# A change to a kernel

A Trainium2 kernel in raw Bass for eight cores. Each change is traced through the code before it is run; then its result is given, and at the end why.

## The inputs

From the reference program:

~~~python
kernel_name = 'mk_seq_postln_d1_jaxref_1024_f1c22a'
~~~

The reference program's inputs, by name, type and shape, before any split over the cores:

~~~text
L0_attn_src: float32 [2, 8192, 1024]
L0_attn_ln1_g: float32 [1024]
L0_attn_ln1_b: float32 [1024]
L0_attn_ln2_g: float32 [1024]
L0_attn_ln2_b: float32 [1024]
L0_attn_W1: float32 [1024, 4096]
L0_attn_b1: float32 [4096]
L0_attn_W2: float32 [4096, 1024]
L0_attn_b2: float32 [1024]
L0_ffn_Wg: float32 [8, 1024]
L0_ffn_bg: float32 [8]
L0_ffn_w1: float32 [8, 2048, 1024]
L0_ffn_w2: float32 [8, 1024, 1024]
~~~

## The kernel

This version passes the check below. Parts that the changes do not touch are left out, as marked.

~~~python
import numpy as np
import ml_dtypes
import concourse.bass as bass
import concourse.mybir as mybir
from concourse.bass_utils import run_bass_kernel_spmd
F32 = mybir.dt.float32
BF16 = mybir.dt.bfloat16
I32 = mybir.dt.int32
U32 = mybir.dt.uint32
AF = mybir.ActivationFunctionType
ALU = mybir.AluOpType
AX = mybir.AxisListType
NCORES = 8
T = 2048
HALO = 256
TH = T + 2 * HALO
D = 1024
DC = 8
H = 16
S = 8192
DFF = 4096
NHC = DFF // 128
NT = T // 128
NKT = TH // 128
NB = NT // 2
E = 8
MDFF = 2048
LN_EPS = 1e-5
CAP = 640
CT = CAP // 128
CH = CAP // 2
NSLOT = E * CAP
ROW = 1088
BIG = 4096.0
W_CT = 512
# ... lines 36 to 41 stand in the diff
    def __init__(self, nc, name):
        self.h = nc.alloc_semaphore(name)
        self.n = 0
    def inc(self, instr, k=1):
        instr.then_inc(self.h, k)
        self.n += k
        return (self.h, self.n)
    def now(self):
        return (self.h, self.n)
class Bump:
    def __init__(self, lo, hi):
        self.at, self.hi = lo, hi
    def take(self, nbytes):
        o = (self.at + 31) // 32 * 32
        self.at = o + nbytes
        assert self.at <= self.hi, (self.at, self.hi)
        return o
class Builder:
# ... lines 60 to 62 left out
        self.te, self.ve, self.se, self.sy, self.ge = nc.tensor, nc.vector, nc.scalar, nc.sync, nc.gpsimd
# ... lines 64 to 73 left out
    def wait(self, eng, *toks):
        for tok in toks:
            if tok is None:
                continue
            h, n = tok
            key = (eng.engine, id(h))
            if self.seen.get(key, 0) >= n:
                continue
            self.seen[key] = n
            eng.wait_ge(h, n)
    def dram(self):
        nc = self.nc
        def ext(name, shape, dt=F32):
            return nc.dram_tensor(name, shape, dt, kind="ExternalInput").ap()
        self.d_srcTB = ext("srcTB", [NKT, 128, DC, 128])
        self.d_srcP = ext("srcP", [TH, D])
        self.d_w1 = ext("w1", [D, DFF])
        self.d_w2 = ext("w2", [DFF, D])
        self.d_b1T = ext("b1T", [128, NHC])
        self.d_rows = ext("rows", [5, D])
        self.d_bg = ext("bg", [1, E])
        self.d_wgT = ext("wgT", [D, E])
        self.d_mw1 = ext("mw1", [E, D, MDFF])
        self.d_mw2 = ext("mw2", [E, D, D])
        self.d_ident = ext("identm", [128, 128], BF16)
        self.d_tri = ext("tri", [128, 2, 128], BF16)
        self.d_sut = ext("sut", [128, 128], BF16)
        self.d_vones = ext("vones", [128, NKT], BF16)
        self.d_misc = ext("misc", [128, 48])
# ... lines 103 to 108 stand in the diff
        def at(name, shape, dt, off):
            return nc.alloc_sbuf_tensor_at(name, shape, dt, offset=off).ap()
        cb = Bump(SBUF_BASE, SBUF_BASE + 4352)
# ... lines 112 to 114 left out
        self.IDENT = con("ident_s", [128, 128], BF16)
        self.TRI = con("tri_s", [128, 2, 128], BF16)
        self.SUT = con("sut_s", [128, 128], BF16)
        self.ONESB = con("onesb_s", [128, 128], BF16)
        self.WG = con("wg_s", [128, DC, E], F32)
        self.WGC = con("wgc_s", [128, DC, 2 * E], BF16)
        self.BG = con("bg_s", [128, E], F32)
        self.B1T = con("b1t_s", [128, NHC], F32)
        self.MISC = con("misc_s", [128, 48], F32)
        self.VONES = con("vones_s", [128, NKT], BF16)
# ... lines 125 to 132 left out
        self.BASEC = con("basec_s", [128, E], F32)
# ... lines 134 to 158 left out
        W2O = W1O + 65536
        RO = W2O + 65536
        self.W1 = at("w1_s", [128, DC, DFF], BF16, W1O)
        self.W2 = at("w2_s", [128, NHC, D], BF16, W2O)
        nb = Bump(RO, SBUF_END)
        u01 = nb.take(2 * 4096)
        g1o = nb.take(4096)
# ... lines 166 to 181 stand in the diff
                  at("u2", [128, D], F32, u23), at("u3", [128, D], F32, u23 + 4096)]
# ... lines 183 to 194 stand in the diff
        self.W2E = [at(f"w2e{k}", [128, DC, D], BF16, W2O + 16384 * k) for k in range(2)]
        w = Bump(W2O + 32768, W2O + 65536)
        self.XT = [at(f"xt{k}", [128, DC, CAP], BF16, w.take(DC * CAP * 2)) for k in range(2)]
# ... lines 198 to 212 left out
        self.PS = nc.alloc_psum_tensor("ps", [128, 8, 512], F32).ap()
        self.PSB = self.PS.bitcast(BF16)
    def sems(self):
# ... lines 216 to 224 stand in the diff
        self.cG1 = Ctr(nc, "c_g1")
        self.cG2 = Ctr(nc, "c_g2")
        self.cU = [Ctr(nc, f"c_u{k}") for k in range(4)]
        self.cAC = [Ctr(nc, f"c_ac{k}") for k in range(4)]
        self.cSB = [Ctr(nc, f"c_sb{k}") for k in range(2)]
        self.cXI = Ctr(nc, "c_xi")
        self.cSC = [Ctr(nc, f"c_sc{k}") for k in range(2)]
        self.cE1 = [Ctr(nc, f"c_e1{k}") for k in range(2)]
        self.cE2 = [Ctr(nc, f"c_e2{k}") for k in range(2)]
        self.cXG = [Ctr(nc, f"c_xg{k}") for k in range(2)]
        self.cGA = [Ctr(nc, f"c_ga{k}") for k in range(8)]
        self.cGS = [Ctr(nc, f"c_gs{k}") for k in range(8)]
        self.cOS = [Ctr(nc, f"c_os{k}") for k in range(3)]
    def preload_set(self, name):
        from concourse.hw_specs import get_activation_tables
        names = list(get_activation_tables(self.nc.m.arch).keys())
        self.se.add_instruction(mybir.InstLoadActFuncSet(
            name=self.nc.get_next_instruction_name(), act_func_set_id=names.index(name),
            ins=[], outs=[]))
    def stats(self, k, src):
        ve, sV = self.ve, self.sV
        ve.bn_stats(self.ST[k][:, 0:6], src[:, 0:512])
        self.wait(ve, sV.inc(ve.bn_stats(self.ST[k][:, 6:12], src[:, 512:1024])))
        self.wait(ve, sV.inc(ve.bn_aggr(self.MV[k], self.ST[k])))
        return sV.inc(ve.tensor_scalar_add(self.VE[k], self.MV[k][:, 1:2], LN_EPS))
# ... lines 250 to 318 stand in the diff
        t = self.sT.inc(te.matmul(self.PS[:, 0, :], self.SRCB[0:64, 2, 0, :], self.SRCB[0:64, 0:4, 0, :],
# ... lines 320 to 330 left out
        self.v_negm = self.sV.inc(ve.tensor_scalar(self.NEGM, self.PS[:, 1, 0:1], -1.0, 24.0, ALU.mult, ALU.add))
    def attention(self):
        te, ve, se, sy, ge = self.te, self.ve, self.se, self.sy, self.ge
        sT, sV, sS = self.sT, self.sV, self.sS
        PS, ES = self.PS, self.ES
# ... lines 336 to 341 stand in the diff
            i, hp = divmod(n, 8)
            b0 = 3 * (n % 2)
            if hp == 0:
                self.wait(te, *(self.k_tok[i + j] for j in range(5)))
# ... lines 346 to 359 left out
        def ex(n):
            b0 = 3 * (n % 2)
            self.wait(se, t_qk[n])
            if n >= 4:
                self.wait(se, t_pv[n - 4])
            src = bass.AP(PS.tensor, PS.offset + 512 * b0, [[4096, 128], [896, 2], [1, 640]])
# ... lines 366 to 374 left out
        def pv(n):
            i, hp = divmod(n, 8)
            g = group(n)
            bank = 6 + g % 2
            if hp == 0:
                self.wait(te, *(self.vt_tok[i + j] for j in range(5)))
            if hp % 3 == 0 and g >= 2:
                self.wait(te, v_ev[g - 2])
            self.wait(te, v_mk[n])
            mm = None
            for hf in range(2):
                c0 = 65 * (2 * (hp % 3) + hf)
                for j in range(5):
                    mm = te.matmul(PS[:, bank, c0:c0 + 65],
                                   ES[:, n % 4, 640 * hf + 128 * j:640 * hf + 128 * j + 128],
# ... lines 390 to 395 stand in the diff
                return
            g = group(n)
            bank, k = 6 + g % 2, g % 2
            h0 = 6 * (hp // 3)
            nh = 6 if hp != 7 else 4
            p = PS[:, bank, 0:65 * nh].rearrange("p (h c) -> p h c", c=65)
            self.wait(ve, t_pv[n])
            self.wait(ve, sV.inc(ve.reciprocal(self.RD[k][:, 0:nh], p[:, :, 64])))
# ... lines 404 to 419 stand in the diff
                ex(n)
            if 0 <= n - 1 < NU:
# ... lines 422 to 424 left out
            if 0 <= n - 4 < NU:
# ... lines 426 to 436 stand in the diff
    def load_u(self, t, *free):
        sy = self.sy
        self.wait(sy, self.ys_tok[t], *free)
        self.u_tok[t] = self.cU[t % 4].inc(sy.dma_start(out=self.U[t % 4], in_=self.d_y[128 * t:128 * t + 128, :]), 16)
    def load_sb(self, t, *free):
        sy, ge = self.sy, self.ge
        self.wait(sy, *free)
        self.sbl_tok[t] = self.cSB[t % 2].inc(
            sy.dma_start(out=self.SB[t % 2], in_=self.d_srcP[HALO + 128 * t:HALO + 128 * t + 128, :]), 16)
    def add_sb(self, t):
        ge = self.ge
        self.wait(ge, self.sbl_tok[t], self.g2_tok)
        self.p_sb[t] = self.sP.inc(ge.tensor_add(self.SB[t % 2], self.SB[t % 2], self.B2L))
    def prep_stats(self, t):
        self.wait(self.ve, self.u_tok[t])
        k = t % 2
        self.p_r1[t] = self.rstd(k, self.stats(k, self.U[t % 4]))
    def prep_affine(self, t):
        ve, se, ge, sV = self.ve, self.se, self.ge, self.sV
        k, u = t % 2, self.U[t % 4]
        self.wait(ve, self.g1_tok)
# ... lines 458 to 469 stand in the diff
        mm = None
# ... lines 471 to 474 left out
    def prep_ut(self, t, *free):
        se = self.se
        self.t_ut[t] = self.transpose8(self.UBF, self.s_ub[t])
        self.wait(se, self.t_ut[t], *free)
        c = 128 * (t % 2)
        self.x_bank3 = self.s_ut[t] = self.sS.inc(
            se.copy(self.UT[:, :, c:c + 128], self.PSB[:, 3, :].rearrange("p (c n) -> p c n", c=DC)))
    def post(self, t):
# ... lines 483 to 489 stand in the diff
        self.wait(ve, sV.inc(ve.scalar_tensor_tensor(u, u, self.MV[k][:, 0:1], self.G2, ALU.subtract, ALU.mult)))
        self.wait(ve, p, self.p_sb[t])
        self.v_sb[t] = sV.inc(ve.scalar_tensor_tensor(u, u, self.RS[k], self.SB[t % 2], ALU.mult, ALU.add))
        self.wait(ve, self.v_sb[t])
        p = self.rstd(k, self.stats(k, u))
        self.wait(ve, p)
# ... lines 496 to 516 stand in the diff
            se.copy(self.HT, self.PSB[:, 3, :].rearrange("p (c n) -> p c n", c=DC)))
    def gate_lo(self, t):
        te, se = self.te, self.se
        self.wait(te, self.s_ht[t], self.v_cum.get(t - 1))
        mm = None
        for dc in range(DC):
            mm = te.matmul(self.PS[:, 2, 0:16], self.HT[:, dc, :], self.WGC[:, dc, :], start=(dc == 0), stop=False)
        t_h = self.sT.inc(mm)
        self.t_lo[t] = tok = self.transpose8(self.LO, self.v_lo[t])
        self.wait(se, tok, t_h)
        self.x_bank3 = self.s_lt[t] = self.sS.inc(
            se.copy(self.HT, self.PSB[:, 3, :].rearrange("p (c n) -> p c n", c=DC)))
    def gate_mm(self, t):
        te, ve, se, sV = self.te, self.ve, self.se, self.sV
        g, PS = self.G, self.PS
        self.wait(te, self.s_lt[t])
        mm = None
        for dc in range(DC):
            mm = te.matmul(PS[:, 2, 0:8], self.HT[:, dc, :], self.WGC[:, dc, 0:8], start=False, stop=(dc == DC - 1))
        self.t_glo[t] = self.sT.inc(mm)
        w = lambda ins: self.wait(ve, sV.inc(ins))
        iota = self.MISC[:, 0:16].rearrange("p (a e) -> p a e", a=2)
        self.wait(ve, self.t_glo[t])
# ... lines 540 to 545 left out
        s_ex = self.sS.inc(se.activation(g["ex"], g["df"], AF.Exp))
        w(ve.max_index(g["ix"], g["srt"], g["lg"]))
# ... lines 548 to 563 stand in the diff
        self.wait(ve, s_ex)
        w(ve.tensor_scalar_add(g["df"], g["ex"], 1.0))
        w(ve.reciprocal(g["w"][:, 0:1], g["df"]))
        w(ve.tensor_mul(g["w"][:, 1:2], g["ex"], g["w"][:, 0:1]))
# ... lines 568 to 580 stand in the diff
                out=self.d_xg, out_offset=bass.IndirectOffsetOnAxis(ap=self.SI[t % 2][:, a:a + 1], axis=0),
                in_=hii, in_offset=None, bounds_check=self.r_slot, oob_is_err=False), 16)
# ... lines 583 to 627 stand in the diff
                bank = n % 2
# ... lines 629 to 634 left out
                t1 = sT.inc(mm)
# ... lines 636 to 697 stand in the diff
        v_fl = sV.inc(ve.tensor_scalar(self.FLAG, g["df"], float(CAP), None, ALU.is_gt))
        for eng in (te, ve, se, sy, ge):
            self.wait(eng, v_fl)
        over = nc.values_load(self.FLAG[0:1, 0:1], min_val=0, max_val=1, skip_runtime_bounds_check_because="written as 0 or 1 by is_gt")
        with nc.If(over > 0):
            saved = dict(self.seen)
            self.dense()
# ... lines 705 to 728 stand in the diff
                out=self.XGI[e % 2],
# ... lines 730 to 738 left out
        na = nb = 0
        def transposes(e, t):
# ... lines 741 to 743 left out
            bank = 4 + 2 * r
# ... lines 745 to 747 left out
            if t == 0 and e >= 2:
                self.wait(te, t_w1[e - 2])
            mm = None
            for dc in range(DC):
# ... lines 752 to 760 stand in the diff
        for t in range(CT):
            transposes(0, t)
        s_sg, v_a = {}, {}
# ... lines 764 to 771 stand in the diff
                self.wait(ge, p0, xg_tok[e])
                if e >= 1:
                    self.wait(ge, *(gs_tok[CT * (e - 1) + x] for x in range(CT)))
                if gi >= 8:
                    self.wait(ge, gs_tok[gi - 8], v_o[gi - 8])
                ga_tok[gi] = self.cGA[sl].inc(ge.indirect_dma_start(
# ... lines 778 to 783 stand in the diff
                ra, rb = na % 2, nb % 2
                na += 1
# ... lines 786 to 807 left out
                if j == 0 and e >= 1:
                    self.wait(ve, t_w2[e - 1, CT - 1])
                v_a[n] = sV.inc(ve.tensor_mul(self.AB[:, j, :].rearrange("p (x n) -> p x n", x=2),
                                              self.SG[n % 2].rearrange("p (x n) -> p x n", x=2),
# ... lines 812 to 817 stand in the diff
                sl = gi % 8
                ra = na % 2
# ... lines 820 to 832 left out
                self.wait(ve, t_w2[e, t], ga_tok[gi])
# ... lines 834 to 844 left out
                def finish(gi=gi, sl=sl, q=q, p_r=p_r, k=k, t=t, e=e):
                    o = gi % 3
                    self.wait(ve, p_r, os_tok.get(gi - 3))
# ... lines 848 to 850 left out
                    os_tok[gi] = self.cOS[o].inc(ge.indirect_dma_start(
# ... lines 852 to 862 stand in the diff
            self.wait(ge, c.now())
        for c in self.cGS:
            self.wait(ge, c.now())
    def dense(self):
        nc = self.nc
        te, ve, se, sy, ge = self.te, self.ve, self.se, self.sy, self.ge
        fT, fV, fS, fP = (Ctr(nc, "f_" + x) for x in "tvsp")
        fD, fO = Ctr(nc, "f_d"), Ctr(nc, "f_o")
        PS, PSB = self.PS, self.PSB
        end_b = (self.t_f1end, self.t_f2end, self.v_cum[NT - 1], self.s_lt[NT - 1],
                 *(self.sc_tok[t] for t in (NT - 2, NT - 1)),
# ... lines 874 to 879 stand in the diff
            rows = self.d_acc[512 * c:512 * c + 512, :].rearrange("(t p) n -> p t n", p=128)
            self.wait(ge, t_end, v_end, o_tok)
            fD.inc(ge.dma_start(out=self.FX, in_=rows), 16)
            self.wait(ge, fD.now())
            d_x = fD.inc(ge.dma_start(out=self.FY, in_=rows), 16)
            self.wait(te, d_x)
            for t in range(4):
                if t:
                    self.wait(te, fS.now())
# ... lines 889 to 895 left out
            self.wait(te, fS.now())
            for e in range(E):
                self.wait(ge, t_end, v_end, d_x)
                fD.inc(ge.dma_start(out=W1E, in_=self.d_mw1[e].rearrange("(c p) n -> p c n", p=128)), 16)
                self.wait(ge, fD.now())
                d_w = fD.inc(ge.dma_start(out=W2E, in_=self.d_mw2[e].rearrange("(c p) n -> p c n", p=128)), 16)
                self.wait(te, d_w, v_end)
                for j in range(DC):
                    if j:
                        self.wait(te, fV.now())
# ... lines 906 to 912 left out
                    if j:
                        self.wait(se, fV.now())
# ... lines 915 to 917 left out
                self.wait(te, fV.now())
                for t in range(4):
                    if t:
                        self.wait(te, fV.now())
# ... lines 922 to 933 left out
            for t in range(4):
# ... lines 935 to 942 left out
                self.wait(sy, v_end)
                o_tok = fO.inc(sy.dma_start(out=self.d_out[512 * c + 128 * t:512 * c + 128 * t + 128, :], in_=self.FO), 16)
        self.wait(sy, o_tok)
# ... lines 946 to 950 left out
def make_inputs(core, X):
    bf = ml_dtypes.bfloat16
    b, t0 = core // 4, 2048 * (core % 4)
    src = np.asarray(X["L0_attn_src"][b], np.float32)
    pad = np.zeros((TH, D), np.float32)
    lo, hi = max(0, t0 - HALO), min(S, t0 + T + HALO)
# ... lines 957 to 960 left out
    k = np.arange(128)[:, None]
    q = np.arange(128)[None, :]
# ... lines 963 to 968 stand in the diff
# ... lines 969 to 995 left out
~~~

## The check

Each version is built for the chip and then run in the instruction-level simulator with its race detector on. The run must end, and the outputs must be finite and agree with the reference within bounds. A version can fail by a data race, a semaphore race, a deadlock, NaN or inf, wrong values, a read of memory that it has not written, or a refusal by the build. The simulator fills memory that was never written with NaN and refuses most reads of bytes that still belong to an earlier tile. The race detector takes semaphore waits and drains, with what follows from them, as order. Queue order serves between TensorE's matmuls and transposes, except in the row-tile case below; on another engine it does not order a compute instruction's write after an earlier compute instruction's read, whatever the distance. It also counts as data races, when nothing orders them, two engines on one PSUM bank and 32-partition quadrant, reads included; two matmuls from different row tiles of one tiling mode into one bank and quadrant; and two Pool instructions in which different Q7 cores both read or both write the same 16 partitions, the cores being counted from each operand's start partition. A wait on an engine's compute instruction covers its earlier compute instructions. Most reads of SBUF or PSUM bytes last written under another tensor's name are refused, padding included.

## Change 1, to the kernel above

~~~diff
--- before.py
+++ after.py
@@ -36,6 +36,7 @@
 W_F = 520
 W_S = 528
 W_T = 536
+PRE = (0, 1, 2, 4, 6)
 SBUF_BASE = 16512
 SBUF_END = 229376 - 64
 class Ctr:
@@ -103,6 +104,8 @@
         self.d_out = nc.dram_tensor("out", [T, D], F32, kind="ExternalOutput").ap()
         self.d_y = nc.dram_tensor("y_d", [T, D], F32, kind="Internal").ap()
         self.d_acc = nc.dram_tensor("acc_d", [T, D], F32, kind="Internal").ap()
+        self.d_pw1 = nc.dram_tensor("pw1_d", [len(PRE), 128, DC, MDFF], BF16, kind="Internal").ap()
+        self.d_pw2 = nc.dram_tensor("pw2_d", [len(PRE), 128, DC, D], BF16, kind="Internal").ap()
         self.d_xg = nc.dram_tensor("xg_d", [NSLOT, ROW // 2], I32, kind="Internal").ap()
     def sbuf(self):
         nc = self.nc
@@ -166,16 +169,17 @@
         b1o = nb.take(4096)
         self.G1 = at("g1_s", [128, D], F32, g1o)
         self.B1 = at("b1_s", [128, D], F32, b1o)
+        self.UBF = at("ubf", [128, D], BF16, nb.take(2048))
         RA = nb.at
         a = Bump(RA, SBUF_END)
         self.SRCB = at("srcb", [128, 7, DC, 128], BF16, a.take(7 * 2048))
         self.VTOK = at("vtok", [128, 7, H, 65], BF16, a.take(7 * 2080))
-        self.VST = at("vst", [128, 2, D], BF16, a.take(2 * 2048))
-        self.ES = at("es", [128, 4, 1280], BF16, a.take(4 * 2560))
-        self.Y = at("ya", [128, 3, D], F32, a.take(3 * 4096))
-        self.TMP = at("tmpa", [128, 2, 384], F32, a.take(2 * 1536))
-        self.ONESF = at("onesf_s", [1, 128], F32, W2O)
-        self.IDENTF = at("identf_s", [128, 128], F32, W2O + 512)
+        self.SF = at("sf", [128, 6, D], F32, a.take(6 * 4096))
+        x = Bump(W2O + 49152, W2O + 65536)
+        self.ES = at("es", [128, 4, 1280], BF16, x.take(4 * 2560))
+        self.TMP = at("tmpa", [128, 2, 384], F32, x.take(2 * 1536))
+        self.ONESF = at("onesf_s", [1, 128], F32, x.take(512))
+        self.IDENTF = at("identf_s", [128, 128], F32, x.take(512))
         b = Bump(RA, SBUF_END)
         u23 = b.take(2 * 4096)
         self.U = [at("u0", [128, D], F32, u01), at("u1", [128, D], F32, u01 + 4096),
@@ -183,12 +187,12 @@
         self.HQ = at("hq", [128, NHC, 256], BF16, b.take(16384))
         self.UT = at("ut", [128, DC, 256], BF16, b.take(4096))
         self.G2 = at("g2_s", [128, D], F32, b.take(4096))
-        self.B2 = at("b2_s", [128, D], F32, b.take(4096))
+        self.B2F = at("b2f_s", [3, D], F32, u23 + 4096)
+        self.B2R = at("b2r_s", [3, D], BF16, b.take(2048))
         self.B2L = at("b2l_s", [128, D], F32, b.take(4096))
         self.SB = [at(f"sb{k}", [128, D], F32, b.take(4096)) for k in range(2)]
         self.HII = [at(f"hi{k}", [128, ROW // 2], I32, b.take(ROW * 2)) for k in range(2)]
         self.HI = [x.bitcast(BF16) for x in self.HII]
-        self.UBF = at("ubf", [128, D], BF16, b.take(2048))
         self.LO = at("lo", [128, D], BF16, b.take(2048))
         self.HT = at("ht", [128, DC, 128], BF16, b.take(2048))
         self.W1E = [at(f"w1e{k}", [128, DC, MDFF], BF16, W1O + 32768 * k) for k in range(2)]
@@ -216,9 +220,11 @@
         nc = self.nc
         self.sT, self.sV, self.sS, self.sP = (Ctr(nc, "s_" + x) for x in "tvsp")
         self.cC = Ctr(nc, "c_const")
+        self.cI = Ctr(nc, "c_ident")
+        self.cB2 = Ctr(nc, "c_b2")
+        self.cPW = [Ctr(nc, f"c_pw{k}") for k in range(len(PRE))]
+        self.cSF = [Ctr(nc, f"c_sf{k}") for k in range(6)]
         self.cK = [Ctr(nc, f"c_k{k}") for k in range(7)]
-        self.cV = [Ctr(nc, f"c_v{k}") for k in range(2)]
-        self.cYL = [Ctr(nc, f"c_yl{k}") for k in range(3)]
         self.cYS = [Ctr(nc, f"c_ys{k}") for k in range(3)]
         self.cW1 = Ctr(nc, "c_w1")
         self.cW2 = Ctr(nc, "c_w2")
@@ -250,69 +256,54 @@
     def rstd(self, k, v_ve):
         self.wait(self.ge, v_ve)
         return self.sP.inc(self.ge.tensor_tensor(self.RS[k], self.VE[k], self.MH, ALU.pow))
-    def load_key_tile(self, kt, *free):
+    def load_key(self, kt, *free):
         ge = self.ge
         self.wait(ge, *free)
         self.k_tok[kt] = self.cK[kt % 7].inc(ge.dma_start(out=self.SRCB[:, kt % 7], in_=self.d_srcTB[kt]), 16)
-        if kt >= 2:
-            self.wait(ge, self.vt_tok[kt - 2])
-        self.vs_tok[kt] = self.cV[kt % 2].inc(
-            ge.dma_start(out=self.VST[:, kt % 2], in_=self.d_srcP[128 * kt:128 * kt + 128, :]), 16)
-    def build_v(self, kt):
+    def load_sf(self, kt, *free):
+        sy = self.sy
+        self.wait(sy, *free)
+        self.sf_tok[kt] = self.cSF[kt % 6].inc(
+            sy.dma_start(out=self.SF[:, kt % 6], in_=self.d_srcP[128 * kt:128 * kt + 128, :]), 16)
+    def build_v(self, kt, *free):
         ge, sl = self.ge, kt % 7
-        self.wait(ge, self.vs_tok[kt], self.v_const)
+        self.wait(ge, *free)
+        self.wait(ge, self.sf_tok[kt], self.v_const)
         ge.tensor_copy(self.VTOK[:, sl, :, 64:65], self.VONES[:, kt:kt + 1].unsqueeze(1).broadcast_to([128, H, 1]))
         self.vt_tok[kt] = self.sP.inc(ge.tensor_copy(
-            self.VTOK[:, sl, :, 0:64], self.VST[:, kt % 2].rearrange("p (h d) -> p h d", h=H)))
+            self.VTOK[:, sl, :, 0:64], self.SF[:, kt % 6].rearrange("p (h d) -> p h d", h=H)))
     def load_w(self, i):
         if i < 8:
             r = self.d_w1.rearrange("(c p) n -> p c n", p=128)
             self.w1_tok = self.cW1.inc(self.ge.dma_start(out=self.W1[:, i, :], in_=r[:, i, :]), 16)
         else:
             j = 4 * (i - 8)
-            if i == 8:
-                self.wait(self.ge, self.v_negm)
             r = self.d_w2.rearrange("(c p) n -> p c n", p=128)
             self.w2_tok = self.cW2.inc(self.ge.dma_start(out=self.W2[:, j:j + 4, :], in_=r[:, j:j + 4, :]), 16)
-    def load_y(self, i, *free):
-        self.wait(self.sy, *free)
-        self.y_tok[i] = self.cYL[i % 3].inc(self.sy.dma_start(
-            out=self.Y[:, i % 3], in_=self.d_srcP[HALO + 128 * i:HALO + 128 * i + 128, :]), 16)
     def prologue(self):
         te, ve, se, sy, ge = self.te, self.ve, self.se, self.sy, self.ge
-        self.k_tok, self.vs_tok, self.vt_tok, self.y_tok = {}, {}, {}, {}
-        c = self.cC
-        for out, in_ in ((self.IDENT, self.d_ident), (self.VONES, self.d_vones), (self.TRI, self.d_tri),
-                         (self.SUT, self.d_sut), (self.B1T, self.d_b1T), (self.MISC, self.d_misc),
-                         (self.WG, self.d_wgT.rearrange("(c p) e -> p c e", p=128)),
-                         (self.BG, self.d_bg.broadcast_to([128, E]))):
-            self.v_const = c.inc(sy.dma_start(out=out, in_=in_), 16)
-        for i in range(3):
-            self.load_y(i)
-        self.cG1.inc(sy.dma_start(out=self.G1, in_=self.d_rows[0:1, :].broadcast_to([128, D])), 16)
-        self.g1_tok = self.cG1.inc(sy.dma_start(out=self.B1, in_=self.d_rows[1:2, :].broadcast_to([128, D])), 16)
+        self.k_tok, self.sf_tok, self.vt_tok = {}, {}, {}
         for kt in (2, 0, 1, 3, 4):
-            self.k_tok[kt] = self.cK[kt].inc(ge.dma_start(out=self.SRCB[:, kt], in_=self.d_srcTB[kt]), 16)
-        for kt in range(5):
-            if kt >= 2:
-                self.wait(ge, self.vt_tok[kt - 2])
-            self.vs_tok[kt] = self.cV[kt % 2].inc(
-                ge.dma_start(out=self.VST[:, kt % 2], in_=self.d_srcP[128 * kt:128 * kt + 128, :]), 16)
-            if kt >= 1:
-                self.build_v(kt - 1)
-        self.build_v(4)
-        self.load_key_tile(5)
-        self.load_key_tile(6)
+            self.load_key(kt)
+        v_ident = self.cI.inc(sy.dma_start(out=self.IDENT, in_=self.d_ident), 16)
+        self.cC.inc(sy.dma_start(out=self.VONES, in_=self.d_vones), 16)
+        self.v_const = self.cC.inc(sy.dma_start(out=self.TRI, in_=self.d_tri), 16)
+        for kt in range(6):
+            self.load_sf(kt)
+        for kt in range(3):
+            self.build_v(kt)
+        self.load_key(5)
+        for kt in range(3, 5):
+            self.build_v(kt)
+        self.load_key(6)
+        for kt in (6, 7):
+            self.load_sf(kt, self.vt_tok[kt - 6])
         ve.memset(self.ONESF, 1.0)
         ve.memset(self.ONESB, 1.0)
         ve.memset(self.MH, -0.5)
         ve.memzero(self.CZ)
         ve.memset(self.CO, 1.0)
-        self.wait(ve, self.v_const)
-        ve.tensor_copy(self.BASEC, self.MISC[:, 24:32])
-        self.wait(ve, self.sV.inc(ve.tensor_copy(self.WGC[:, :, 0:E], self.WG)))
-        self.sV.inc(ve.scalar_tensor_tensor(self.WGC[:, :, E:2 * E], self.WGC[:, :, 0:E], -1.0, self.WG,
-                                            ALU.mult, ALU.add))
+        self.wait(ve, v_ident)
         v_id = self.sV.inc(ve.tensor_copy(self.IDENTF, self.IDENT))
         self.preload_set("exp_and_others")
         self.wait(te, *(self.k_tok[k] for k in (0, 1, 2, 3)))
@@ -336,6 +327,7 @@
         NU = NT * 8
         t_qk, t_pv, s_ex, v_mk, v_ev = {}, {}, {}, {}, {}
         self.wait(se, self.v_negm)
+        self.wait(ve, self.v_const)
         self.wait(te, self.v_negm)
         tri = self.TRI.unsqueeze(1).broadcast_to([128, 2, 2, 128])
         def qk(n):
@@ -390,6 +382,13 @@
                                    self.VTOK[:, (i + j) % 7, 2 * hp + hf, :],
                                    start=(j == 0), stop=(j == 4))
             t_pv[n] = sT.inc(mm)
+        def load_consts():
+            for out, in_ in ((self.SUT, self.d_sut), (self.B1T, self.d_b1T), (self.MISC, self.d_misc),
+                             (self.WG, self.d_wgT.rearrange("(c p) e -> p c e", p=128)),
+                             (self.BG, self.d_bg.broadcast_to([128, E]))):
+                self.c2_tok = self.cG1.inc(sy.dma_start(out=out, in_=in_), 16)
+            self.cG1.inc(sy.dma_start(out=self.G1, in_=self.d_rows[0:1, :].broadcast_to([128, D])), 16)
+            self.g1_tok = self.cG1.inc(sy.dma_start(out=self.B1, in_=self.d_rows[1:2, :].broadcast_to([128, D])), 16)
         def evict(n):
             i, hp = divmod(n, 8)
             if hp not in (2, 5, 7):
@@ -404,16 +403,21 @@
             tmp = self.TMP[:, k, 0:64 * nh].rearrange("p (h c) -> p h c", c=64)
             v_ev[g] = sV.inc(ve.tensor_mul(tmp, p[:, :, 0:64],
                                            self.RD[k][:, 0:nh].unsqueeze(2).broadcast_to([128, nh, 64])))
-            self.wait(ve, v_ev[g], self.y_tok[i])
-            y = self.Y[:, i % 3, 64 * h0:64 * (h0 + nh)]
+            self.wait(ve, v_ev[g], self.sf_tok[i + 2], self.vt_tok[i + 2])
+            y = self.SF[:, (i + 2) % 6, 64 * h0:64 * (h0 + nh)]
             v = sV.inc(ve.tensor_add(y, y, self.TMP[:, k, 0:64 * nh]))
             if hp == 7:
                 self.wait(sy, v)
                 self.ys_tok[i] = self.cYS[i % 3].inc(
-                    sy.dma_start(out=self.d_y[128 * i:128 * i + 128, :], in_=self.Y[:, i % 3]), 16)
-                if i + 3 < NT:
-                    self.load_y(i + 3, self.ys_tok[i])
+                    sy.dma_start(out=self.d_y[128 * i:128 * i + 128, :], in_=self.SF[:, (i + 2) % 6]), 16)
+                if i == 0:
+                    load_consts()
+                if i + 8 < NKT:
+                    self.load_sf(i + 8, self.ys_tok[i])
+                if i in (3, 4):
+                    self.load_u(i - 3)
         self.ys_tok = {}
+        self.u_tok, self.p_r1, self.v_u = {}, {}, {}
         for n in range(NU + 4):
             if n < NU:
                 qk(n)
@@ -426,11 +430,19 @@
                 evict(n - 4)
             if n % 8 == 3 and n < NU:
                 i = n // 8
-                self.load_w(i)
                 if i + 5 < NKT:
-                    self.build_v(i + 5)
+                    self.build_v(i + 5, t_pv[8 * (i - 1) - 1] if i >= 2 else None)
                 if i >= 1 and i + 6 < NKT:
-                    self.load_key_tile(i + 6, t_pv[8 * i - 1])
+                    self.load_key(i + 6, t_qk[8 * i - 1])
+                if i < 12:
+                    self.load_w(i)
+                elif i >= 14:
+                    self.load_w(i - 2)
+            if n == NU - 12:
+                self.prep_stats(0)
+                self.prep_stats(1)
+            if n in (NU - 8, NU - 4):
+                self.prep_affine((n - NU + 8) // 4)
         self.t_attn = t_pv[NU - 1]
         self.s_attn = s_ex[NU - 1]
         self.v_attn = sV.now()
@@ -458,12 +470,10 @@
         self.wait(ve, sV.inc(ve.scalar_tensor_tensor(u, u, self.MV[k][:, 0:1], self.G1, ALU.subtract, ALU.mult)))
         self.wait(ve, self.p_r1[t])
         self.v_u[t] = sV.inc(ve.scalar_tensor_tensor(u, u, self.RS[k], self.B1, ALU.mult, ALU.add))
+    def prep_cast(self, t):
+        se = self.se
         self.wait(se, self.v_u[t], self.t_ut.get(t - 1))
-        self.s_ub[t] = self.sS.inc(se.copy(self.UBF, u))
-    def prep_res(self, t):
-        ge = self.ge
-        self.wait(ge, self.s_ub[t], self.g2_tok)
-        self.p_ur[t] = self.sP.inc(ge.tensor_add(self.U[t % 4], self.U[t % 4], self.B2))
+        self.s_ub[t] = self.sS.inc(se.copy(self.UBF, self.U[t % 4]))
     def transpose8(self, src, *toks):
         te = self.te
         self.wait(te, *toks, self.x_bank3)
@@ -483,7 +493,7 @@
         ve, se, sy, sV = self.ve, self.se, self.sy, self.sV
         k, u = 2 + t % 2, self.U[t % 4]
         b = 4 + 2 * (t % 2)
-        self.wait(ve, self.t_f2[t], self.p_ur[t])
+        self.wait(ve, self.t_f2[t], self.s_ub[t])
         self.v_f2[t] = sV.inc(ve.tensor_add(u, u, self.PS[:, b:b + 2, :].rearrange("p b n -> p (b n)")))
         self.wait(ve, self.v_f2[t])
         p = self.rstd(k, self.stats(k, u))
@@ -496,21 +506,19 @@
         self.v_x1[t] = sV.inc(ve.tensor_scalar(u, u, self.MV[k][:, 0:1], self.RS[k], ALU.subtract, ALU.mult))
         self.wait(sy, self.v_x1[t])
         self.ac_tok[t] = self.cAC[t % 4].inc(sy.dma_start(out=self.d_acc[128 * t:128 * t + 128, :], in_=u), 16)
-        self.wait(se, self.v_x1[t], self.sc_tok.get(t - 2), self.xi_tok)
-        self.s_hi[t] = self.sS.inc(se.copy(self.HI[t % 2][:, 0:D], u))
-        if t % 2 == 0:
-            self.low(t)
         if t + 2 < NT:
             self.load_sb(t + 2, self.v_sb[t])
             self.add_sb(t + 2)
+    def hi_cast(self, t):
+        se = self.se
+        self.wait(se, self.v_x1[t], self.sc_tok.get(t - 2), self.xi_tok if t % 2 else None)
+        self.s_hi[t] = self.sS.inc(se.copy(self.HI[t % 2][:, 0:D], self.U[t % 4]))
     def low(self, t):
         ve = self.ve
         self.wait(ve, self.s_hi[t], self.t_lo.get(t - 1))
         self.v_lo[t] = self.sV.inc(ve.tensor_sub(self.LO, self.U[t % 4], self.HI[t % 2][:, 0:D]))
     def gate_hi(self, t):
         se = self.se
-        if t % 2:
-            self.low(t)
         tok = self.transpose8(self.HI[t % 2], self.s_hi[t])
         self.wait(se, tok, self.t_glo.get(t - 1))
         self.x_bank3 = self.s_ht[t] = self.sS.inc(
@@ -548,16 +556,12 @@
         w(ve.tensor_copy(g["ixf"], g["ix"][:, 0:2]))
         w(ve.tensor_tensor(g["oh"], iota, g["ixf"].unsqueeze(2).broadcast_to([128, 2, E]), ALU.is_equal))
         v_ind = sV.inc(ve.tensor_add(g["ind"], g["oh"][:, 0, :], g["oh"][:, 1, :]))
-        self.wait(te, v_ind)
-        te.matmul(PS[:, 2, 16:24], self.SUT, g["ind"], start=True, stop=True)
-        t_c = self.sT.inc(te.matmul(PS[:, 2, 24:32], self.ONESB, g["ind"], start=False, stop=True,
-                                    skip_group_check=True))
         sV.inc(ve.tensor_tensor(g["mm"][:, 0:1], g["ixf"][:, 0:1], g["ixf"][:, 1:2], ALU.min))
         w(ve.tensor_tensor(g["mm"][:, 1:2], g["ixf"][:, 0:1], g["ixf"][:, 1:2], ALU.max))
         w(ve.tensor_tensor(g["ohm"], iota, g["mm"].unsqueeze(2).broadcast_to([128, 2, E]), ALU.is_equal))
         hii = self.HII[t % 2]
         hif = hii.bitcast(F32)
-        self.wait(ve, self.sc_tok.get(t - 2), self.xi_tok)
+        self.wait(ve, self.sc_tok.get(t - 2), self.xi_tok if t % 2 else self.v_hi0)
         sV.inc(ve.tensor_scalar(hii[:, W_F:W_F + 16].rearrange("p (a e) -> p a e", a=2), g["ohm"],
                                 self.MISC[:, 32 + t:33 + t], BIG, ALU.mult, ALU.add))
         sV.inc(ve.tensor_scalar(hii[:, W_T:W_T + 1], self.MISC[:, 32 + t:33 + t], BIG, None, ALU.add))
@@ -568,13 +572,22 @@
         w(ve.tensor_mul(g["ow"], g["oh"], g["w"].unsqueeze(2).broadcast_to([128, 2, E])))
         w(ve.tensor_add(self.CTALL[:, t, :], g["ow"][:, 0, :], g["ow"][:, 1, :]))
         sV.inc(ve.tensor_copy(hif[:, W_CT:W_CT + 8], self.CTALL[:, t, :]))
+        self.v_ind[t] = v_ind
+    def gate_cnt(self, t):
+        te, ve, ge, sV = self.te, self.ve, self.ge, self.sV
+        g, PS = self.G, self.PS
+        hii = self.HII[t % 2]
+        w = lambda ins: self.wait(ve, sV.inc(ins))
+        self.wait(te, self.v_ind[t])
+        te.matmul(PS[:, 2, 16:24], self.SUT, g["ind"], start=True, stop=True)
+        t_c = self.sT.inc(te.matmul(PS[:, 2, 24:32], self.ONESB, g["ind"], start=False, stop=True,
+                                    skip_group_check=True))
         self.wait(ve, t_c)
         w(ve.tensor_add(g["sl"], PS[:, 2, 16:24], self.BASEC))
         self.v_cum[t] = sV.inc(ve.tensor_add(self.BASEC, PS[:, 2, 24:32], self.BASEC))
         w(ve.tensor_mul(g["so"], g["oh"], g["sl"].unsqueeze(1).broadcast_to([128, 2, E])))
         w(ve.tensor_reduce(g["sf"], g["so"], AX.X, ALU.add))
         v_si = sV.inc(ve.tensor_copy(self.SI[t % 2], g["sf"]))
-        ge = self.ge
         self.wait(ge, v_si, self.s_hi[t], self.xi_tok)
         for a in range(2):
             self.sc_tok[t] = self.cSC[t % 2].inc(ge.indirect_dma_start(
@@ -583,45 +596,62 @@
     def ffn(self):
         te, ve, se, sy, ge = self.te, self.ve, self.se, self.sy, self.ge
         sT, sV, sS = self.sT, self.sV, self.sS
-        self.u_tok, self.sbl_tok, self.p_sb, self.p_r1, self.v_u, self.s_ub = {}, {}, {}, {}, {}, {}
-        self.p_ur, self.t_ut, self.s_ut, self.t_f2, self.v_f2, self.v_sb = {}, {}, {}, {}, {}, {}
-        self.v_x1, self.ac_tok, self.s_hi, self.v_lo, self.t_lo, self.s_ht = {}, {}, {}, {}, {}, {}
-        self.s_lt, self.t_glo, self.v_cum, self.sc_tok = {}, {}, {}, {}
+        self.sbl_tok, self.p_sb, self.s_ub, self.t_ut, self.s_ut, self.t_f2 = {}, {}, {}, {}, {}, {}
+        self.v_f2, self.v_sb, self.v_x1, self.ac_tok, self.s_hi, self.v_lo = {}, {}, {}, {}, {}, {}
+        self.t_lo, self.s_ht, self.s_lt, self.t_glo, self.v_ind, self.v_cum, self.sc_tok = {}, {}, {}, {}, {}, {}, {}
         self.x_bank3 = None
         after_a = (self.t_attn, self.s_attn, self.v_attn)
-        self.load_u(0)
-        self.load_u(1)
-        self.wait(sy, *after_a, *(self.ys_tok[i] for i in range(NT - 3, NT)))
-        for o, r in ((self.G2, 2), (self.B2L, 3), (self.B2, 4)):
+        last_ys = tuple(self.ys_tok[i] for i in range(NT - 6, NT))
+        for e in (te, se, sy, ge):
+            self.wait(e, *after_a)
+        for e in (ve, sy):
+            self.wait(e, *after_a, *last_ys)
+        self.load_w(14)
+        self.load_w(15)
+        self.cB2.inc(sy.dma_start(out=self.B2F, in_=self.d_rows[4:5, :].broadcast_to([3, D])), 16)
+        for o, r in ((self.G2, 2), (self.B2L, 3)):
             self.g2_tok = self.cG2.inc(sy.dma_start(out=o, in_=self.d_rows[r:r + 1, :].broadcast_to([128, D])), 16)
+        self.load_u(2)
         self.load_sb(0)
         self.load_sb(1)
-        self.wait(ve, *after_a, self.ys_tok[NT - 1], self.ys_tok[NT - 2], self.ys_tok[NT - 3])
-        hi1 = self.HII[1]
-        ve.memset(self.HII[0], 0)
-        sV.inc(ve.memset(hi1[:, 0:W_F], 0))
-        v_in = sV.inc(ve.memset(hi1[:, W_F:ROW // 2], int(BIG)))
-        self.xi_tok = None
-        self.wait(sy, v_in)
-        self.xi_tok = self.cXI.inc(sy.dma_start(
+        for t in (0, 1):
+            self.prep_cast(t)
+            self.prep_ut(t)
+        sV.inc(ve.memset(self.HII[0], 0))
+        self.v_hi0 = sV.now()
+        sV.inc(ve.memset(self.HII[1][:, 0:W_F], 0))
+        v_in = sV.inc(ve.memset(self.HII[1][:, W_F:ROW // 2], int(BIG)))
+        self.wait(ve, self.c2_tok)
+        ve.tensor_copy(self.BASEC, self.MISC[:, 24:32])
+        self.wait(ve, sV.inc(ve.tensor_copy(self.WGC[:, :, 0:E], self.WG)))
+        sV.inc(ve.scalar_tensor_tensor(self.WGC[:, :, E:2 * E], self.WGC[:, :, 0:E], -1.0, self.WG,
+                                       ALU.mult, ALU.add))
+        lo = self.LO[0:3, :]
+        self.wait(ve, self.cB2.now())
+        for k in range(3):
+            self.wait(ve, sV.inc(ve.tensor_copy(lo, self.B2F)))
+            m = self.MISC[0:3, 16 + k:17 + k]
+            if k == 0:
+                sV.inc(ve.tensor_scalar(self.B2R, lo, m, None, ALU.mult))
+            else:
+                sV.inc(ve.scalar_tensor_tensor(self.B2R, lo, m, self.B2R, ALU.mult, ALU.add))
+            self.wait(ve, sV.inc(ve.tensor_sub(self.B2F, self.B2F, lo)))
+        v_b2 = sV.now()
+        self.load_u(3, v_b2)
+        self.wait(se, v_in, self.c2_tok)
+        self.xi_tok = self.cXI.inc(se.dma_start(
             out=self.d_xg.rearrange("(t p) c -> p t c", p=128),
             in_=self.HII[1].unsqueeze(1).broadcast_to([128, NSLOT // 128, ROW // 2])), 16)
-        self.load_u(2)
-        self.load_u(3)
-        self.wait(se, *after_a)
-        self.wait(ge, *after_a)
-        for t in (0, 1):
-            self.prep_stats(t)
-        for t in (0, 1):
-            self.prep_affine(t)
-            self.prep_ut(t)
-            self.prep_res(t)
-            self.add_sb(t)
+        self.add_sb(0)
+        self.add_sb(1)
         self.wait(te, self.w1_tok)
+        precast = self.precast_list()
         s_h = {}
-        t_f1end = None
         for b in range(NB):
             ta, tb = 2 * b, 2 * b + 1
+            pa, pb = ta - 2, tb - 2
+            na, nb = ta + 2, tb + 2
+            more = b + 1 < NB
             self.wait(te, self.s_ut[ta], self.s_ut[tb])
             for hc in range(NHC):
                 n = b * NHC + hc
@@ -636,62 +666,117 @@
                 self.wait(se, t1)
                 s_h[n] = sS.inc(se.activation(self.HQ[:, hc, :], self.PS[:, bank, 0:256], AF.Relu,
                                               bias=self.B1T[:, hc:hc + 1]))
-                t_f1end = t1
+                self.t_f1end = t1
                 if b > 0:
                     if hc == 0:
-                        self.post(tb - 2)
+                        self.post(pb)
                     if hc == 1:
-                        self.gate_hi(ta - 2)
+                        self.gate_hi(pa)
                     if hc == 4:
-                        self.gate_lo(ta - 2)
+                        self.gate_lo(pa)
                     if hc == 7:
-                        self.gate_mm(ta - 2)
-                    if hc == 16:
-                        self.gate_hi(tb - 2)
-                    if hc == 19:
-                        self.gate_lo(tb - 2)
-                    if hc == 22:
-                        self.gate_mm(tb - 2)
-                if b + 1 < NB and hc == 24:
+                        self.gate_mm(pa)
+                    if hc == 12:
+                        self.gate_cnt(pa)
+                        self.hi_cast(pb)
+                        self.low(pb)
+                    if hc == 14:
+                        self.gate_hi(pb)
+                    if hc == 17:
+                        self.gate_lo(pb)
+                    if hc == 20:
+                        self.gate_mm(pb)
+                    if hc == 24:
+                        self.gate_cnt(pb)
+                    if hc == 4 and precast:
+                        precast.pop(0)()
+                if more and hc == 15:
                     if b > 0:
-                        self.load_u(ta + 2, self.ac_tok[ta - 2], self.s_hi[ta - 2], self.v_lo[ta - 2])
-                        self.load_u(tb + 2, self.ac_tok[tb - 2], self.s_hi[tb - 2], self.v_lo[tb - 2])
-                    self.prep_stats(ta + 2)
-                    self.prep_stats(tb + 2)
-                    self.prep_affine(ta + 2)
-            self.wait(te, self.w2_tok)
+                        self.load_u(na, self.ac_tok[pa], self.s_hi[pa], self.v_lo[pa])
+                        self.load_u(nb, self.ac_tok[pb], self.s_hi[pb], self.v_lo[pb])
+                if more and hc == 21:
+                    self.prep_stats(na)
+                    self.prep_affine(na)
+                if more and hc == 26:
+                    self.prep_stats(nb)
+                    self.prep_affine(nb)
+            self.wait(te, self.w2_tok, v_b2)
             for k, t in enumerate((ta, tb)):
                 if t >= 2:
                     self.wait(te, self.v_f2[t - 2])
+                if k == 1:
+                    self.post(ta)
+                for hf in range(2):
+                    te.matmul(self.PS[:, 4 + 2 * k + hf, :], self.ONESB[0:3, :], self.B2R[:, 512 * hf:512 * hf + 512],
+                              start=True, stop=False)
                 mm = None
                 for hc in range(NHC):
                     self.wait(te, s_h[b * NHC + hc])
                     for hf in range(2):
                         mm = te.matmul(self.PS[:, 4 + 2 * k + hf, :], self.HQ[:, hc, 128 * k:128 * k + 128],
-                                       self.W2[:, hc, 512 * hf:512 * hf + 512], start=(hc == 0), stop=(hc == NHC - 1))
-                    if b + 1 < NB and hc == 10:
-                        if k == 0:
-                            self.prep_ut(ta + 2, t_f1end)
-                            self.prep_res(ta + 2)
-                            self.prep_affine(tb + 2)
-                        else:
-                            self.prep_ut(tb + 2)
-                            self.prep_res(tb + 2)
+                                       self.W2[:, hc, 512 * hf:512 * hf + 512], start=False, stop=(hc == NHC - 1))
+                    if hc == 7:
+                        self.t_f2q = [sT.inc(mm)]
+                    if hc == 15:
+                        self.t_f2q.append(sT.inc(mm))
+                    if more and k == 0:
+                        if hc == 2:
+                            self.prep_cast(na)
+                        if hc == 8:
+                            self.prep_ut(na, self.t_f1end)
+                        if hc == 16:
+                            self.prep_cast(nb)
+                        if hc == 22:
+                            self.prep_ut(nb)
+                    if k == 1:
+                        if hc == 4 and precast:
+                            precast.pop(0)()
+                        if hc == 22:
+                            self.hi_cast(ta)
+                            self.low(ta)
+                        if not more and hc == 25:
+                            self.gate_hi(ta)
+                        if not more and hc == 28:
+                            self.gate_lo(ta)
                 self.t_f2[t] = sT.inc(mm)
-                if k == 0:
-                    self.post(ta)
-        self.post(NT - 1)
-        for t in (NT - 2, NT - 1):
-            self.gate_hi(t)
-            self.gate_lo(t)
-            self.gate_mm(t)
-        self.t_f1end, self.t_f2end = t_f1end, self.t_f2[NT - 1]
+        while precast:
+            precast.pop(0)()
+        ta, tb = NT - 2, NT - 1
+        self.post(tb)
+        self.gate_mm(ta)
+        self.gate_cnt(ta)
+        self.hi_cast(tb)
+        self.low(tb)
+        self.gate_hi(tb)
+        self.gate_lo(tb)
+        self.gate_mm(tb)
+        self.gate_cnt(tb)
+        self.t_f2end = self.t_f2[NT - 1]
+    def precast_list(self):
+        ge = self.ge
+        def part(x, w, lo, hi):
+            def go():
+                src, dst = ((self.d_mw1, self.d_pw1), (self.d_mw2, self.d_pw2))[w]
+                self.pw_tok[x] = self.cPW[x].inc(ge.dma_start(
+                    out=dst[x][:, lo:hi, :],
+                    in_=src[PRE[x]].rearrange("(c p) n -> p c n", p=128)[:, lo:hi, :]), 16)
+            return go
+        self.pw_tok = {}
+        out = []
+        for x in range(len(PRE)):
+            out += [part(x, 0, 0, 4), part(x, 0, 4, 8), part(x, 1, 0, 8)]
+        return out
     def moe_entry(self):
         nc = self.nc
         te, ve, se, sy, ge = self.te, self.ve, self.se, self.sy, self.ge
         sV = self.sV
         g = self.G
         self.preload_set("silu_and_others")
+        self.e1_tok, self.e2_tok = {}, {}
+        for e in (0, 1):
+            self.load_w1e(e, self.t_f1end)
+        for e in (0, 1):
+            self.load_w2e(e, self.t_f2q[e])
         self.wait(ve, sV.now())
         self.wait(ve, sV.inc(ve.tensor_sub(g["sl"], self.BASEC, self.MISC[:, 24:32])))
         self.wait(ve, sV.inc(ve.tensor_reduce(g["df"], g["sl"], AX.X, ALU.max)))
@@ -705,24 +790,37 @@
             self.seen = saved
         with nc.Else():
             self.sparse()
-    def load_expert(self, e, *free):
-        ge, k = self.ge, e % 2
-        self.wait(ge, *free)
-        self.e1_tok[e] = self.cE1[k].inc(
-            ge.dma_start(out=self.W1E[k], in_=self.d_mw1[e].rearrange("(c p) n -> p c n", p=128)), 16)
-        self.e2_tok[e] = self.cE2[k].inc(
-            ge.dma_start(out=self.W2E[k], in_=self.d_mw2[e].rearrange("(c p) n -> p c n", p=128)), 16)
+    def load_w1e(self, e, *free):
+        if e in PRE:
+            self.wait(self.sy, self.pw_tok[PRE.index(e)], *free)
+            self.e1_tok[e] = self.cE1[e % 2].inc(
+                self.sy.dma_start(out=self.W1E[e % 2], in_=self.d_pw1[PRE.index(e)]), 16)
+            return []
+        def part(c):
+            def go():
+                self.wait(self.ge, *free)
+                self.e1_tok[e] = self.cE1[e % 2].inc(self.ge.dma_start(
+                    out=self.W1E[e % 2][:, c:c + 2, :],
+                    in_=self.d_mw1[e].rearrange("(c p) n -> p c n", p=128)[:, c:c + 2, :]), 16)
+            return go
+        return [part(c) for c in (0, 2, 4, 6)]
+    def load_w2e(self, e, *free):
+        if e in PRE:
+            self.wait(self.sy, self.pw_tok[PRE.index(e)], *free)
+            self.e2_tok[e] = self.cE2[e % 2].inc(
+                self.sy.dma_start(out=self.W2E[e % 2], in_=self.d_pw2[PRE.index(e)]), 16)
+            return
+        self.wait(self.ge, *free)
+        self.e2_tok[e] = self.cE2[e % 2].inc(self.ge.dma_start(
+            out=self.W2E[e % 2], in_=self.d_mw2[e].rearrange("(c p) n -> p c n", p=128)), 16)
     def sparse(self):
         te, ve, se, sy, ge = self.te, self.ve, self.se, self.sy, self.ge
         sT, sV, sS, sP = self.sT, self.sV, self.sS, self.sP
         PS, PSB = self.PS, self.PSB
-        self.e1_tok, self.e2_tok = {}, {}
         xg_tok, ga_tok, gs_tok, os_tok = {}, {}, {}, {}
         t_xt, s_xt, t_w1, t_w2, v_y, v_o = {}, {}, {}, {}, {}, {}
         end_b = (self.t_f2end, self.v_cum[NT - 1], self.s_lt[NT - 1], self.sc_tok[NT - 1], self.sc_tok[NT - 2],
                  *(self.ac_tok[t] for t in range(NT - 4, NT)))
-        self.load_expert(0, self.t_f1end, self.t_f2end)
-        self.load_expert(1)
         def load_xg(e, *free):
             self.wait(sy, *free)
             xg_tok[e] = self.cXG[e % 2].inc(sy.dma_start(
@@ -752,9 +850,13 @@
                 mm = te.matmul(PSB[:, bank, 128 * dc:128 * dc + 128], self.XGS[e % 2][:, t, 128 * dc:128 * dc + 128],
                                self.IDENT, is_transpose=True, start=True, stop=True)
             t_xt[e, t] = sT.inc(mm)
-            self.wait(se, t_xt[e, t])
-            s_xt[e, t] = sS.inc(se.copy(self.XT[e % 2][:, :, 128 * t:128 * t + 128],
-                                        PSB[:, bank, :].rearrange("p (c n) -> p c n", c=DC)))
+            xt, src = self.XT[e % 2][:, :, 128 * t:128 * t + 128], PSB[:, bank, :].rearrange("p (c n) -> p c n", c=DC)
+            if e == 0 and t % 2:
+                self.wait(ve, t_xt[e, t])
+                s_xt[e, t] = sV.inc(ve.tensor_copy(xt, src))
+            else:
+                self.wait(se, t_xt[e, t])
+                s_xt[e, t] = sS.inc(se.copy(xt, src))
             ring_b[r] = [s_xt[e, t]]
         self.wait(se, *end_b)
         self.wait(ve, *end_b)
@@ -764,8 +866,6 @@
         pend = []
         for e in range(E):
             k = e % 2
-            if e >= 1 and e + 1 < E:
-                self.load_expert(e + 1, t_w1[e - 1], t_w2[e - 1, CT - 1])
             for t in range(CT):
                 gi = CT * e + t
                 sl = gi % 8
@@ -778,6 +878,8 @@
                     out=self.GA[sl], out_offset=None, in_=self.d_acc,
                     in_offset=bass.IndirectOffsetOnAxis(ap=self.XGI[k][:, t, W_T:W_T + 1], axis=0),
                     bounds_check=self.r_tok, oob_is_err=False), 16)
+            if e >= 1 and e + 1 < E and e + 1 not in PRE:
+                self.load_w2e(e + 1, t_w2[e - 1, CT - 1])
             self.wait(te, self.e1_tok[e], *(s_xt[e, t] for t in range(CT)))
             for j in range(DC):
                 n = DC * e + j
@@ -812,6 +914,7 @@
                                               PS[:, bb:bb + 2, 0:CH]))
                 ring_b[rb] = [v_a[n]]
             t_w1[e] = sT.now()
+            parts = self.load_w1e(e + 2, t_w1[e]) if e + 2 < E else []
             self.wait(te, self.e2_tok[e])
             for t in range(CT):
                 gi = CT * e + t
@@ -852,11 +955,15 @@
                         out=self.d_out, out_offset=bass.IndirectOffsetOnAxis(ap=self.XGI[k][:, t, W_S + e:W_S + e + 1], axis=0),
                         in_=self.OS[o], in_offset=None, bounds_check=self.r_tok, oob_is_err=False), 16)
                 pend.append(finish)
+                if parts:
+                    parts.pop(0)()
                 if len(pend) > 1:
                     pend.pop(0)()
             while pend:
                 pend.pop(0)()
             if e + 2 < E:
+                if e + 2 in PRE:
+                    self.load_w2e(e + 2, t_w2[e, CT - 1])
                 load_xg(e + 2, t_xt[e, CT - 1], v_y[CT * e + CT - 1],
                         *(gs_tok[CT * e + t] for t in range(CT)), *(os_tok[CT * e + t] for t in range(CT)))
         for c in self.cOS:
@@ -874,6 +981,7 @@
                  *(self.ac_tok[t] for t in range(NT - 4, NT)))
         for eng in (te, ve, se, sy, ge):
             self.wait(eng, *end_b)
+        self.wait(ge, *self.e1_tok.values(), *self.e2_tok.values())
         W1E, W2E = self.W1E[0], self.W2E[0]
         o_tok = t_end = v_end = None
         for c in range(4):
@@ -963,6 +1071,7 @@
     tri = np.stack([(k >= q), (k <= q)], axis=1).astype(np.float32).astype(bf)
     misc = np.zeros((128, 48), np.float32)
     misc[:, 0:16] = np.tile(np.arange(8), 2)[None, :]
+    misc[0:3, 16:19] = np.eye(3)
     misc[:, 24:32] = (np.arange(8) * CAP)[None, :]
     misc[:, 32:48] = np.arange(16)[None, :] * 128 + np.arange(128)[:, None] - BIG
     f = lambda n: np.asarray(X[n], np.float32)
~~~

### Trace

1. Hunks in order.
 - Constants: `PRE` is added.
 - DRAM: `d_pw1` and `d_pw2` hold bf16 copies of five experts.
 - SBUF: `UBF` moves in front of RA. `SF` (6 x 4096) replaces `VST` and `Y`. `ES`, `TMP`, `ONESF`, `IDENTF` move to W2O+49152. `B2` becomes `B2F` (inside u3) and `B2R`.
 - Semaphores: adds `cI`, `cB2`, `cPW`, `cSF`; drops `cV`, `cYL`; `cYS` stays at three.
 - Prologue: `load_key`, `load_sf`, `build_v` and `load_w` are rewritten and the constants split.
 - Attention: evict adds into `SF`, then calls `load_consts`, `load_sf(i + 8)`, `load_u`. The loop is rescheduled and gains prep work for tiles 0 and 1.
 - FFN helpers: `prep_res` is gone, `prep_cast` and `hi_cast` are split out, and `gate_cnt` is cut from `gate_mm`.
 - `ffn`: new entry waits, three-row bias matmul, new schedule, precast DMAs.
 - MoE: `load_w1e` and `load_w2e`, some XT evictions on VectorE, an extra wait in `dense`, an identity in `misc`.

2. Space. Region a now takes 14336 + 14560 + 24576 = 53472 bytes against 58592 before; moving `UBF` costs 2048, so its end falls by 3072. Region b swaps 4096 + 2048 for 2048, which with `UBF` in front also ends lower. The x bump takes 10240 + 3072 + 512 + 512 = 14336 of 16384. It fits.

3. Does `load_w` overwrite `ES`? Item i >= 8 writes W2O + 8192*(i-8). Items 8 to 13 end at W2O+49152, exactly where x starts. Items 14 and 15 follow `self.wait(e, *after_a)` on ge, which covers the last PE read of `ES`, the exps and the VectorE work. The dropped `v_negm` wait protected the old places of `ONESF` and `IDENTF`, which no longer lie under item 8.

4. Key and value slots. At i=2, `build_v(7)` writes VTOK slot 0, last read by tile 0, whose last unit is 7; the argument is `t_pv[7]`. At i=14, kt 19 replaces kt 12 in slot 5, last used by tile 12, and `t_pv[103]` is its last unit. `load_key(i + 6, t_qk[8 * i - 1])` at i=1 writes SRCB slot 0 after unit 7 of tile 0. Both frees match.

5. SF slots. Tile i adds into kt i+2, and d_srcP row HALO+128i is row 128(i+2), so the source data agree. VectorE waits `self.sf_tok[i + 2], self.vt_tok[i + 2]`, so the Pool copy precedes the overwrite. `load_sf(i + 8, self.ys_tok[i])` refills the slot just stored. The slots for kt 0 and 1 are refilled after vt_tok[0] and vt_tok[1]. No data race here.

6. Store semaphores in that same block. `self.cYS[i % 3].inc(...)` is issued per tile. In the old code `load_y(i + 3, self.ys_tok[i])` ran for i <= 12, so sy waited on store i before issuing store i+3 on the same counter. Now the wait comes with `if i + 8 < NKT`, and NKT = 2560/128 = 20, so only i <= 11 has it. Does any store now share its counter with an unfinished one?
 - cYS[0] serves i = 0, 3, 6, 9, 12, 15, with totals 16, 32, 48, 64, 80, 96.
 - At i=3 sy has already waited 16 (from load_sf(8)), then issues the store for 32: ordered.
 - At i=9, load_sf(17) waits 64. At i=12, the store counts to 80 and i+8 = 20, so nothing waits.
 - At i=15, sy waits only v (VectorE) and issues the store counting to 96. The printed lines between contain no wait on ys_tok[12]; `load_u` runs only at i = 3 and 4.
 So the stores of tiles 12 and 15 can both be in flight on cYS[0].

7. Does anything wait on the lower value? `last_ys = tuple(self.ys_tok[i] for i in range(NT - 6, NT))` covers 10 to 15. Then `for e in (ve, sy): self.wait(e, *after_a, *last_ys)`. For sy, `seen` holds 64 on cYS[0], 64 on cYS[1] and 64 on cYS[2], so ys_tok[10] and ys_tok[11] are skipped. ys_tok[12] = 80 emits `wait_ge(cYS[0], 80)`. Then 13 (cYS[1], 80), 14 (cYS[2], 80) and 15 (cYS[0], 96) follow.
 The 80 can be reached by part of store 12's sixteen increments plus part of store 15's. The Trainium skill's DMA page says that increments come per engine, that completion is not FIFO per issuing engine, and that two DMAs in flight on one semaphore let a wait pass early. VectorE may also wait 64 and then 80. Could its 64 for tile 10 on cYS[1] be mixed too? Store 13 was issued after sy waited ys_tok[10], so 64 is fully met by then.
 The following wait for 96 restores the data order, so values do not suffer. The wait for 80 nevertheless has different increments that can meet it.

8. The same question for cG1. `c2_tok` is 80 while G1 and B1 carry the count to 112. VectorE already waited `g1_tok` (112) in `prep_affine`, so its c2 wait is skipped. ScalarE does `self.wait(se, v_in, self.c2_tok)`: v_in comes first, and it is a VectorE increment made after that 112. All increments precede the wait, so this one is sound.

9. Bias rows. `lo`, `B2R` and `B2F` start at partition 0; `m` is a [3,1] fp32 scalar. Each read-after-write is behind a `self.wait(ve, sV.inc(...))`. `B2F` lies in u3, and `load_u(3, v_b2)` waits for it. The matmul contracts over 3 partitions of bf16 `ONESB`; each half writes its bank with start=True before the sums with start=False, two different banks, so the written bits are right.

10. Gate split. `gate_cnt` starts a group in bank 2 columns 16:24, clearing bits after `gate_mm` of that tile has finished its own group; `gate_lo` of the next tile waits `v_cum`. `hi_cast(0)` has no xi wait, but v_x1[0] follows VectorE's memset of HII[0]. HII[1] waits xi_tok.

11. Expert loads. `t_f2q[0]` comes after hc 7 of the last tile, whose W2 rows 0 to 7 are W2E[0]; `t_f2q[1]` covers rows 8 to 15. `pw_tok[x]` is taken after all three parts are issued and is a full total. `dense` waits for these loads before reusing the slots.

12. Weighing. Layout, slots, bias and gate hold on the printed lines. The fault is the shortened wait range in evict against the widened `last_ys`: 80 on cYS[0] is awaited while the store of tile 15 may already be counting there. It is built into the issue order, independent of data, and met at the entry of `ffn`. Forecast: a semaphore race on c_ys0, with wrong values unlikely to come first.

Verdict before the run: it fails with a semaphore race (chance of passing: 8 in 100).

### Result

The version failed with a semaphore race.

~~~text
SemaphoreRace: DVE (I-4263) waits for semaphore $125 c_ys0 >= 80, which can be met by SP (I-3570) (incremented it to 80) and also by SP (I-4248) (incremented it to 96): on hardware the wait may pass after either.
~~~

## Trying a fix

Steps 6 and 7 found it: DVE's wait for c_ys0 >= 80 means store 12, while SP's store 15 counts to 96 unordered. Store i must wait for store i-3. Step 8's c_g1 wait repeats the slip: G1 and B1 are unordered behind 80, so ScalarE should await 112.

~~~diff
--- before.py
+++ after.py
@@ -408,5 +408,5 @@
             v = sV.inc(ve.tensor_add(y, y, self.TMP[:, k, 0:64 * nh]))
             if hp == 7:
-                self.wait(sy, v)
+                self.wait(sy, v, self.ys_tok.get(i - 3))
                 self.ys_tok[i] = self.cYS[i % 3].inc(
                     sy.dma_start(out=self.d_y[128 * i:128 * i + 128, :], in_=self.SF[:, (i + 2) % 6]), 16)
@@ -639,5 +639,5 @@
         v_b2 = sV.now()
         self.load_u(3, v_b2)
-        self.wait(se, v_in, self.c2_tok)
+        self.wait(se, v_in, self.g1_tok)
         self.xi_tok = self.cXI.inc(se.dma_start(
             out=self.d_xg.rearrange("(t p) c -> p t c", p=128),
~~~

SP now sees 80 on c_ys0 before it issues store 15, so the increments to 96 follow those that DVE counts. Earlier stores already had that order through load_sf, so the wait is new only at tile 15, and store 12 depends on nothing later: no deadlock. ScalarE waits for the full 112 on c_g1. No space changes. The remaining risk is a second fault in the rescheduled FFN or expert loads, much of which rests on left-out lines. Chance of passing: 72 in 100.

The patched version stopped with an error in the simulator.

~~~text
RuntimeError: Attempt to update semaphore #146 c_e11 in software dma but it must start at 0 and instead its value is 16
~~~

### A second try, on top of the first

The run no longer reports the race on c_ys0; another fault that it hid now shows. The message says that a software DMA updates c_e11, which must then start at 0 but holds 16. c_e11 is cE1[1]. Expert 1 is in PRE, so load_w1e issues its load from SP and counts 16 there. Expert 3 is not, and its four parts are issued from Pool on the same cE1[1]. The branch on PRE in load_w1e set this off; before, Pool issued every expert load. load_w2e repeats it on cE2[1] with experts 1 and 3. Pool loads need counters that no SP load has touched. One per weight serves experts 3, 5 and 7, and keeps the precast loads on SP. Printed lines show no other counter so mixed.

~~~diff
--- before.py
+++ after.py
@@ -237,4 +237,6 @@
         self.cSC = [Ctr(nc, f"c_sc{k}") for k in range(2)]
         self.cE1 = [Ctr(nc, f"c_e1{k}") for k in range(2)]
+        self.cP1 = Ctr(nc, "c_p1")
+        self.cP2 = Ctr(nc, "c_p2")
         self.cE2 = [Ctr(nc, f"c_e2{k}") for k in range(2)]
         self.cXG = [Ctr(nc, f"c_xg{k}") for k in range(2)]
@@ -800,5 +802,5 @@
             def go():
                 self.wait(self.ge, *free)
-                self.e1_tok[e] = self.cE1[e % 2].inc(self.ge.dma_start(
+                self.e1_tok[e] = self.cP1.inc(self.ge.dma_start(
                     out=self.W1E[e % 2][:, c:c + 2, :],
                     in_=self.d_mw1[e].rearrange("(c p) n -> p c n", p=128)[:, c:c + 2, :]), 16)
@@ -812,5 +814,5 @@
             return
         self.wait(self.ge, *free)
-        self.e2_tok[e] = self.cE2[e % 2].inc(self.ge.dma_start(
+        self.e2_tok[e] = self.cP2.inc(self.ge.dma_start(
             out=self.W2E[e % 2], in_=self.d_mw2[e].rearrange("(c p) n -> p c n", p=128)), 16)
     def sparse(self):
~~~

c_p1 and c_p2 are counted only by Pool and start at 0. TensorE waits for 64, 128 and 192 on c_p1 and for 16, 32 and 48 on c_p2. Expert 5 starts only after matmuls of expert 3 that waited for its full load, and expert 7 likewise behind expert 5, so no count mixes. Two more semaphores are taken, with the failing one at 146 of the 256 on the core, of which some are reserved. The risk left is a later fault in the sparse phase, which the run had only begun. Chance of passing: 82 in 100.

The patched version passed the check.

The pass confirms both cures together: store 15 now follows store 12, and Pool's expert loads have counters of their own. The patched version was not run on a chip. The overlap of stores 12 and 15 is given up; six `cYS` counters would keep it. "Step 8's c_g1 wait repeats the slip" is false: `v_in` follows VectorE's wait for 112, so all seven loads had landed. That edit is needless, and no run tested it alone.

## Why change 1 failed

For a wait for at least a count of DMA increments, an increment that it did not count and that the waiter does not already know to have landed must be ordered after the wait or after the increments it counted. The DMA page of the Trainium skill asks for one semaphore per in-flight slot, since up to 16 engines finish independently. Before the change, `self.load_y(i + 3, self.ys_tok[i])` ran up to i = 12 and made SP wait for store 12 before store 15.

The second fault has its own rule: a semaphore that a software DMA updates must be 0 at its first such use. The message says so, and the same page asks for a dedicated semaphore that is 0 at first DMA use. Waiting for SP's load of expert 1 does not help, because its count stays.

On a chip the wait for 80 can pass early, but `ve` and `sy` each wait for 96 in the same call before touching anything, so by the code no data would be harmed (not run).

The trace in hindsight. Steps 6 and 7 decided the first result and hold. Step 7 also rightly cleared VectorE's wait for 64 on tile 10, since SP waited `ys_tok[10]` before store 13; the same holds for tile 11 and store 14. Step 8 holds too: all increments of `cG1` come before ScalarE's wait. Step 11 checked when the expert slots are free and whether the totals are full, but not which engine raises `cE1[1]` and `cE2[1]`. The first try's run stopped there, so a second fault lay behind the race and the trace did not foresee it. The patched version's pass found no fault in steps 9 and 10. Neither fault needed a left-out line.

To carry over. When a change removes or shortens a per-trip wait on a rotating DMA semaphore, list the totals of the last trips and check that no later wait names an intermediate total while the next DMA on that counter may be in flight without being ordered after that total or after the wait. When it moves some DMAs of a counter from Pool to another engine, check that Pool's first DMA on that counter still finds it at 0.
